# First full version: layernorm, gated recurrence and top-2 routed FFN in one hand-synchronised five-engine kernel using split float32r matmuls

A Trainium2 kernel in raw Bass, reviewed for correctness before it was run.

## The reference

~~~python
import numpy as np
import jax
import jax.numpy as jnp
def _softmax(x, axis=-1):
    return jax.nn.softmax(x, axis=axis)
def _gelu(x):
    return jax.nn.gelu(x, approximate=True)
def _silu(x):
    return jax.nn.silu(x)
def _sigmoid(x):
    return jax.nn.sigmoid(x)
def _layernorm(x, axis=-1, eps=1e-05):
    m = jnp.mean(x, axis=axis, keepdims=True)
    v = jnp.var(x, axis=axis, keepdims=True)
    return (x - m) / jnp.sqrt(v + eps)
def _scatter_add(tgt, idx, src, axis=0):
    return tgt.at[idx].add(src)
def _segment_sum(src, seg, n):
    return jax.ops.segment_sum(src, seg, n)
kernel_name = 'mk_recurrent_d1_jaxref_r2_0768df'
def setup_inputs(seed: int=0):
    np.random.seed(seed)
    _w = jnp.asarray
    def _L0_attn_setup():
        import jax, jax.numpy as jnp
        import numpy as np
        B, T, D, R = (8, 1024, 1024, 4)
        key = jax.random.key(seed)
        ks = jax.random.split(key, 9)
        u = jax.random.normal(ks[0], (B, T, D), dtype=jnp.float32)
        a = 3.0 + 0.2 * jax.random.uniform(ks[1], (D,), dtype=jnp.float32)
        b = 0.02 * jax.random.normal(ks[2], (D,), dtype=jnp.float32)
        c = 0.02 * jax.random.normal(ks[3], (D,), dtype=jnp.float32)
        d = 0.02 * jax.random.normal(ks[4], (D,), dtype=jnp.float32)
        gate_w = jax.random.normal(ks[5], (D, D), dtype=jnp.float32) / np.float32(np.sqrt(D))
        gate_b = jnp.zeros((D,), dtype=jnp.float32)
        d_lr_u = 0.02 * jax.random.normal(ks[6], (D, R), dtype=jnp.float32)
        d_lr_v = 0.02 * jax.random.normal(ks[7], (R, D), dtype=jnp.float32)
        return {'u': u, 'a': a, 'b': b, 'c': c, 'd': d, 'gate_w': gate_w, 'gate_b': gate_b, 'd_lr_u': d_lr_u, 'd_lr_v': d_lr_v}
    _L0_attn_in = _L0_attn_setup()
    def _L0_ffn_setup():
        import jax, jax.numpy as jnp
        import numpy as np
        TOP_K = 2
        key = jax.random.key(seed)
        ks = jax.random.split(key, 5)
        B, S, D, INTER, E = (4, 1024, 1024, 1024, 8)
        x = jax.random.normal(ks[0], (B, S, D), dtype=jnp.float32)
        w1 = jax.random.normal(ks[1], (INTER, D), dtype=jnp.float32) * (1.0 / np.sqrt(D))
        w3 = jax.random.normal(ks[2], (INTER, INTER), dtype=jnp.float32) * (1.0 / np.sqrt(INTER))
        w2 = jax.random.normal(ks[3], (D, INTER), dtype=jnp.float32) * (1.0 / np.sqrt(INTER))
        wr = jax.random.normal(ks[4], (E, D), dtype=jnp.float32) * (1.0 / np.sqrt(D))
        return {'x': x, 'w1': w1, 'w3': w3, 'w2': w2, 'wr': wr}
    _L0_ffn_in = _L0_ffn_setup()
    _d = {'L0_attn_u': _L0_attn_in['u'], 'L0_attn_a': _L0_attn_in['a'], 'L0_attn_b': _L0_attn_in['b'], 'L0_attn_c': _L0_attn_in['c'], 'L0_attn_d': _L0_attn_in['d'], 'L0_attn_gate_w': _L0_attn_in['gate_w'], 'L0_attn_gate_b': _L0_attn_in['gate_b'], 'L0_attn_d_lr_u': _L0_attn_in['d_lr_u'], 'L0_attn_d_lr_v': _L0_attn_in['d_lr_v'], 'L0_ffn_w1': _L0_ffn_in['w1'], 'L0_ffn_w3': _L0_ffn_in['w3'], 'L0_ffn_w2': _L0_ffn_in['w2'], 'L0_ffn_wr': _L0_ffn_in['wr']}
    _x0 = _d['L0_attn_u']
    _d['L0_attn_u'] = jax.random.normal(jax.random.fold_in(jax.random.key(seed), 1), (4, 1024, 1024), dtype=_x0.dtype)
    del _x0
    return _d
def reference(L0_attn_u, L0_attn_a, L0_attn_b, L0_attn_c, L0_attn_d, L0_attn_gate_w, L0_attn_gate_b, L0_attn_d_lr_u, L0_attn_d_lr_v, L0_ffn_w1, L0_ffn_w3, L0_ffn_w2, L0_ffn_wr):
    def _L0_attn_ref(u, a, b, c, d, gate_w, gate_b, d_lr_u, d_lr_v):
        import jax, jax.numpy as jnp
        import numpy as np
        B, T, D, R = (8, 1024, 1024, 4)
        Bs, Ts, Ds = u.shape
        rank = d_lr_u.shape[1]
        g = jax.nn.sigmoid(jnp.einsum('btd,ed->bte', u, gate_w) + gate_b)
        u_g = u * g
        aa = jnp.tanh(a)
        u_mean = jnp.mean(u_g, axis=1, keepdims=True)
        d_lr = u_mean @ d_lr_u @ d_lr_v / max(1.0, float(rank))
        d_eff = d + d_lr
        G = jnp.cumprod(jnp.broadcast_to(aa, (Ts, Ds)), axis=0)
        bu = b * u_g
        G_safe = G.at[0].set(jnp.maximum(G[0], 1e-06))
        z = bu / G_safe
        s = G * jnp.cumsum(z, axis=1)
        y = c * s + d_eff * u_g
        return y
    def _L0_ffn_ref(x, w1, w3, w2, wr):
        import jax, jax.numpy as jnp
        import numpy as np
        TOP_K = 2
        B, S, D = x.shape
        xr = x.reshape(-1, D)
        route_probs = jax.nn.softmax(xr @ wr.T, axis=-1)
        routes_k, indices_k = jax.lax.top_k(route_probs, TOP_K)
        gates = routes_k / jnp.sum(routes_k, axis=-1, keepdims=True)
        h = jax.nn.silu(xr @ w1.T)
        h = jax.nn.silu(h @ w3.T)
        h = h @ w2.T
        out = jnp.zeros_like(xr)
        for k in range(TOP_K):
            out = out.at[indices_k[:, k]].add(gates[:, k:k + 1] * h)
        return out.reshape(B, S, D)
    x = L0_attn_u
    xn = _layernorm(x, axis=-1)
    s = _L0_attn_ref(xn, L0_attn_a, L0_attn_b, L0_attn_c, L0_attn_d, L0_attn_gate_w, L0_attn_gate_b, L0_attn_d_lr_u, L0_attn_d_lr_v)
    g = _silu(_L0_ffn_ref(xn, L0_ffn_w1, L0_ffn_w3, L0_ffn_w2, L0_ffn_wr))
    x = x + s * g
    return x
_drawn_inputs = setup_inputs
def setup_inputs(seed=0):
    import zlib
    import numpy as np
    out = dict(_drawn_inputs(seed))
    spreads = {'L0_attn_gate_b': (0.0, 0.8)}
    factors = {'L0_attn_a': 8.0,
     'L0_attn_b': 8.0,
     'L0_attn_c': 8.0,
     'L0_attn_gate_w': 4.385,
     'L0_attn_d_lr_u': 8.0,
     'L0_attn_d_lr_v': 8.0,
     'L0_ffn_w1': 7.842,
     'L0_ffn_w3': 2.955,
     'L0_ffn_wr': 8.0}
    for name, (base, spread) in spreads.items():
        noise = np.random.default_rng([zlib.crc32(name.encode()), seed]).standard_normal(out[name].shape)
        drawn = base * np.exp(spread * noise) if base else spread * noise
        out[name] = jnp.asarray(drawn.astype(out[name].dtype))
    for name, factor in factors.items():
        out[name] = (out[name] * factor).astype(out[name].dtype)
    return out
~~~

## The kernel

A first version; none has passed the check yet.

The routed FFN scatters only into rows 0 to 7 and `silu(0)` is zero, so every other output row is a copy of `x`. The kernel streams 128-token tiles through a three-slot ring, normalises and transposes them, and runs the gate, W1 and W3 products as three float32r matmuls on high and low parts. Because W2 is linear, the gate-weighted sum over tokens is accumulated in two PSUM banks first, and W2 is applied once to the eight resulting rows. One shared step list drives the engines, so all of them walk the work in the same order.

~~~python
from contextlib import ExitStack
import concourse.bass as bass
from concourse import mybir
P = 128
D = 1024
KT = D // P
TOK = 4096
SEQ = 1024
CH = 512
NCH = TOK // CH
TPC = CH // P
E = 8
RANK = 4
EPS = 1e-5
SLOTS = 3
F32 = mybir.dt.float32
F32R = mybir.dt.float32r
U32 = mybir.dt.uint32
ALU = mybir.AluOpType
ACT = mybir.ActivationFunctionType
AX = mybir.AxisListType
CA, CB, CC, CD, CG, CU, CV, CW, CN = 0, 8, 16, 24, 32, 40, 72, 104, 168
class Waiter:
    def __init__(self, eng):
        self.eng = eng
        self.seen = {}
    def __call__(self, sem, value):
        if value > self.seen.get(id(sem), 0):
            self.seen[id(sem)] = value
            self.eng.wait_ge(sem, value)
def plan():
    visits = []
    for t in range(TPC):
        visits.append((t, "X", False))
    for t in range(TPC, 2 * TPC):
        visits.append((t, "H", False))
    for t in range(TPC, TOK // P):
        visits.append((t, "X", True))
    weights = [(m, k) for m in ("g", "w1", "w3", "w2") for k in range(KT)]
    groups, steps = [], []
    second = []
    def mm(*g):
        groups.append(g)
        steps.append(("MM", len(groups) - 1))
        if g[0] == "L2":
            second.append(len(groups) - 1)
    def s(*a):
        steps.append(a)
    s("XA", 0)
    for v in range(TPC):
        if v + 1 < TPC:
            s("XA", v + 1)
        s("XB", v)
        s("XT", v)
    for k in range(KT):
        s("W", k)
    for e in range(KT):
        if e == 0:
            s("XA", TPC)
        if e % 2 == 0:
            s("XB", TPC + e // 2)
            if e < 6:
                s("XA", TPC + e // 2 + 1)
        mm("G", 0, e)
        if e % 2 == 0:
            s("XT", TPC + e // 2)
        else:
            s("W", KT + e // 2)
    for e in range(KT):
        mm("G", 1, e)
        if e % 2 == 0:
            s("W", KT + 4 + e // 2)
    for c in range(NCH):
        nxt = 2 * TPC + c * TPC
        for f in range(KT):
            if f == KT - 1 and c + 1 < NCH:
                s("XA", nxt)
            mm("L1", c, f)
            if c == 0:
                s("W", 2 * KT + f)
                if f < 4:
                    s(f"AT{f}", 0)
            if f == 0 and c > 0:
                s("PH", 8 * c - 1)
            if f == 4:
                s("LG", c)
            if f == 5:
                s("RA", c)
            if f == 6:
                s("RB", c)
        for j in range(TPC):
            if c + 1 < NCH:
                s("XB", nxt + j)
                if j + 1 < TPC:
                    s("XA", nxt + j + 1)
            for h in range(2):
                mm("L2", c, j, h)
                if j + h > 0:
                    s("PH", 8 * c + 2 * j + h - 1)
                if h == 0 and c + 1 < NCH:
                    s("XT", nxt + j)
                if c + 1 == NCH:
                    s("W", 3 * KT + 2 * j + h)
                    if j == 2:
                        s("Y8", h)
    s("PH", 8 * NCH - 1)
    s("FIN", 0)
    return visits, weights, groups, second, steps
def program(nc, x, gwT, w1T, w3T, w2T, small, out):
    visits, weights, groups, second, steps = plan()
    gat = {g: n for n, g in enumerate(groups)}
    items = [(s[0], s[1]) for s in steps if s[0] in ("XA", "W")]
    ring_of = {it: n for n, it in enumerate(items)}
    w_dram = {"g": gwT, "w1": w1T, "w3": w3T, "w2": w2T}
    t_need = [2 * TPC] + [2 * TPC * (c + 2) for c in range(1, NCH)]
    with ExitStack() as ctx:
        def sb(name, shape, dt=F32):
            return ctx.enter_context(nc.sbuf_tensor(name, shape, dt))
        def sem(name):
            return ctx.enter_context(nc.semaphore(name))
        W1h, W1l = sb("W1h", [P, KT, D], F32R), sb("W1l", [P, KT, D], F32R)
        W3h, W3l = sb("W3h", [P, KT, D], F32R), sb("W3l", [P, KT, D], F32R)
        Xh, Xl = sb("Xh", [P, KT, CH], F32R), sb("Xl", [P, KT, CH], F32R)
        Hh, Hl = sb("Hh", [P, KT, CH], F32R), sb("Hl", [P, KT, CH], F32R)
        ring = sb("ring", [P, SLOTS, D])
        xn = sb("xn", [P, D])
        tmp = sb("tmp", [P, 2, CH])
        h2h, h2l = sb("h2h", [P, CH], F32R), sb("h2l", [P, CH], F32R)
        lg16 = sb("lg16", [16, CH])
        cst = sb("cst", [P, CN])
        ident = sb("ident", [P, P])
        ones = sb("ones", [P, P])
        two = sb("two", [16, E])
        iota = sb("iota", [P, E])
        wrr = sb("wrr", [P, KT, 2 * E], F32R)
        st = sb("st", [P, 2, 12])
        mv = sb("mv", [P, 2, 2])
        ve = sb("ve", [P, 2])
        rs = sb("rs", [P, 2])
        mhalf = sb("mhalf", [P, 1])
        L = sb("L", [P, TPC, E])
        m8 = sb("m8", [P, TPC, E])
        ix = sb("ix", [P, TPC, E], U32)
        ixf = sb("ixf", [P, TPC, 2])
        dl = sb("dl", [P, TPC])
        th = sb("th", [P, TPC])
        g12 = sb("g12", [P, 2, TPC])
        Pa = sb("Pa", [P, TPC, E])
        Pb = sb("Pb", [P, TPC, E])
        Pr = sb("Pr", [P, TPC, 2 * E], F32R)
        hb = sb("hb", [P, KT])
        aa = sb("aa", [P, KT])
        us = sb("us", [P, 2, KT])
        um = sb("um", [P, KT])
        pr = sb("pr", [P, KT, RANK])
        prs = sb("prs", [P, RANK])
        rr = sb("rr", [P, RANK])
        de = sb("de", [P, KT])
        ug8 = sb("ug8", [P, KT, E])
        Gt = sb("Gt", [P, KT, E])
        Gi = sb("Gi", [P, KT, E])
        y = sb("y", [P, KT, E])
        oh, ol = (h[:, 0:KT * E].rearrange("p (k e) -> p k e", e=E) for h in (h2h, h2l))
        main = [ctx.enter_context(nc.psum_tensor(f"main{i}", [P, CH], F32)) for i in range(3)]
        tb = [ctx.enter_context(nc.psum_tensor(f"tb{i}", [P, CH], F32)) for i in range(2)]
        lgp = ctx.enter_context(nc.psum_tensor("lgp", [P, CH], F32))
        acc = [ctx.enter_context(nc.psum_tensor(f"acc{i}", [P, CH], F32)) for i in range(2)]
        s_ld = [sem(f"s_ld{i}") for i in range(SLOTS)]
        s_st = [sem(f"s_st{i}") for i in range(SLOTS)]
        s_cp = sem("s_cp")
        s_cst = sem("s_cst")
        s_id = sem("s_id")
        s_po = sem("s_po")
        s_hb = sem("s_hb")
        s_wrh = sem("s_wrh")
        s_wr = sem("s_wr")
        s_dv = sem("s_dv")
        s_mv = sem("s_mv")
        s_rs = sem("s_rs")
        s_xn = sem("s_xn")
        s_T = sem("s_T")
        s_thi = sem("s_thi")
        s_tlo = sem("s_tlo")
        s_whi = sem("s_whi")
        s_wlo = sem("s_wlo")
        s_mm = sem("s_mm")
        s_ev = sem("s_ev")
        s_lo = sem("s_lo")
        s_ph = sem("s_ph")
        s_lg = sem("s_lg")
        s_lge = sem("s_lge")
        s_lgt = sem("s_lgt")
        s_lgc = sem("s_lgc")
        s_dl = sem("s_dl")
        s_th = sem("s_th")
        s_p = sem("s_p")
        s_um = sem("s_um")
        s_ra = sem("s_ra")
        s_att = sem("s_att")
        s_y = sem("s_y")
        s_yt = sem("s_yt")
        s_ye = sem("s_ye")
        s_x8 = sem("s_x8")
        s_f = sem("s_f")
        s_fa = sem("s_fa")
        s_fv = sem("s_fv")
        s_out = sem("s_out")
        NI, NV, NW = len(items), len(visits), len(weights)
        slot_of = [n % SLOTS for n in range(NI)]
        x8_slot, a16_slot, fin_slot = [(NI + i) % SLOTS for i in range(3)]
        a16 = ring[0:16, a16_slot, :]
        x8 = ring[0:E, x8_slot, :]
        fin = ring[0:E, fin_slot, :]
        y8 = xn[0:E, :]
        def loaded(wait, it):
            n = ring_of[it]
            wait(s_ld[n % SLOTS], 16 * (n // SLOTS + 1))
        def dest(v):
            t, where, _ = visits[v]
            hi, lo = (Xh, Xl) if where == "X" else (Hh, Hl)
            return hi, lo, (t % TPC) * P
        def w_dst(w):
            m, k = weights[w]
            hi, lo = (W1h, W1l) if m in ("w1", "w2") else (W3h, W3l)
            return hi[:, k, :], lo[:, k, :]
        def gate_x(c):
            return (Xh, Xl) if c == 0 else (Hh, Hl)
        block = ctx.enter_context(nc.Block())
        @block.sync
        def _(eng):
            wait = Waiter(eng)
            stored = [0] * SLOTS
            def store(n):
                kind, i = items[n]
                if kind != "XA" or not visits[i][2]:
                    return
                t = visits[i][0]
                loaded(wait, items[n])
                eng.dma_start(out[t * P:(t + 1) * P, :], ring[:, slot_of[n], :]).then_inc(s_st[slot_of[n]], 16)
                stored[slot_of[n]] += 16
            def free(n):
                if n < SLOTS:
                    return
                kind, i = items[n - SLOTS] if n - SLOTS < NI else (None, 0)
                if kind == "XA":
                    wait(s_xn, i + 1)
                    if stored[n % SLOTS]:
                        wait(s_st[n % SLOTS], stored[n % SLOTS])
                elif kind == "W":
                    wait(s_wlo, i + 1)
            for n in range(NI):
                free(n)
                kind, i = items[n]
                if kind == "XA":
                    t = visits[i][0]
                    src = x[t * P:(t + 1) * P, :]
                else:
                    m, k = weights[i]
                    src = w_dram[m][k * P:(k + 1) * P, :]
                eng.dma_start(ring[:, slot_of[n], :], src).then_inc(s_ld[slot_of[n]], 16)
                if n >= 1:
                    store(n - 1)
                if (kind, i) == ("W", 2 * KT - 1):
                    eng.dma_start(out[E:CH, :], x[E:CH, :]).then_inc(s_cp, 16)
            store(NI - 1)
            free(NI)
            eng.dma_start(x8, x[0:E, :]).then_inc(s_x8, 16)
            for h in range(2):
                wait(s_f, 2 + h)
                eng.dma_start(out[0:E, h * CH:(h + 1) * CH], fin[:, h * CH:(h + 1) * CH]).then_inc(s_out, 16)
            wait(s_cp, 16)
            for q in range(SLOTS):
                wait(s_st[q], stored[q])
            wait(s_out, 32)
        @block.gpsimd
        def _(eng):
            wait = Waiter(eng)
            eng.memset(ident[:, :], 0.0).then_inc(s_po, 1)
            eng.memset(ones[:, :], 1.0).then_inc(s_id, 1)
            eng.memset(two[:, :], 0.0).then_inc(s_po, 1)
            eng.memset(mhalf[:, :], -0.5).then_inc(s_po, 1)
            wait(s_po, 2)
            eng.affine_select(out=ident[:, :], in_=ident[:, :], compare_op=ALU.not_equal, fill=1.0,
                              base=0, pattern=[[-1, P]], channel_multiplier=1).then_inc(s_id, 1)
            eng.affine_select(out=two[:, :], in_=two[:, :], compare_op=ALU.not_equal, fill=1.0,
                              base=0, pattern=[[-1, E]], channel_multiplier=1).then_inc(s_po, 1)
            wait(s_po, 4)
            eng.affine_select(out=two[:, :], in_=two[:, :], compare_op=ALU.not_equal, fill=1.0,
                              base=-E, pattern=[[-1, E]], channel_multiplier=1).then_inc(s_id, 1)
            eng.iota(iota[:, :], pattern=[[1, E]], base=0, channel_multiplier=0,
                     allow_small_or_imprecise_dtypes=True).then_inc(s_id, 1)
            n = 4
            for v in range(NV):
                b = v % 2
                wait(s_mv, v + 1)
                eng.tensor_scalar(ve[:, b:b + 1], mv[:, b, 1:2], EPS, None, ALU.add).then_inc(s_po, 1)
                n += 1
                wait(s_po, n)
                eng.tensor_tensor(rs[:, b:b + 1], ve[:, b:b + 1], mhalf[:, :], ALU.pow).then_inc(s_rs, 1)
        @block.scalar
        def _(eng):
            wait = Waiter(eng)
            eng.dma_start(cst[:, :], small).then_inc(s_cst, 16)
            wait(s_cst, 16)
            eng.activation(hb[:, :], cst[:, CG:CG + KT], ACT.Copy, scale=0.5).then_inc(s_hb, 1)
            eng.activation(aa[:, :], cst[:, CA:CA + KT], ACT.Tanh).then_inc(s_hb, 1)
            eng.activation(wrr[:, :, 0:E], cst[:, CW:CW + KT * E].rearrange("p (k e) -> p k e", e=E),
                           ACT.Copy).then_inc(s_wrh, 1)
            for kind, i in steps:
                if kind == "W":
                    m, k = weights[i]
                    loaded(wait, (kind, i))
                    if m == "w3":
                        wait(s_mm, gat[("G", 1, KT - 1)] + 1)
                    if m == "w2":
                        wait(s_mm, gat[("L1", NCH - 1, KT - 1)] + 1)
                    eng.activation(w_dst(i)[0], ring[:, slot_of[ring_of[(kind, i)]], :], ACT.Copy).then_inc(s_whi, 1)
                elif kind == "XT":
                    hi, lo, t0 = dest(i)
                    for h in range(2):
                        wait(s_T, 2 * i + h + 1)
                        eng.activation(hi[:, 4 * h:4 * h + 4, t0:t0 + P],
                                       tb[h][:, :].rearrange("p (k t) -> p k t", t=P), ACT.Copy).then_inc(s_thi, 1)
                elif kind == "MM":
                    g = groups[i]
                    wait(s_mm, i + 1)
                    if i >= 2:
                        wait(s_lo, i - 1)
                    ps = main[i % 3][:, :]
                    if g[0] == "G":
                        e = g[2]
                        wait(s_hb, 1)
                        eng.activation(tmp[:, i % 2, :], ps, ACT.Tanh, bias=hb[:, e:e + 1], scale=0.5).then_inc(s_ev, 1)
                        continue
                    eng.activation(tmp[:, i % 2, :], ps, ACT.Silu)
                    if g[0] == "L1":
                        hi = Hh[:, g[2], :]
                    else:
                        hi = h2h[:, :]
                        wait(s_ph, second.index(i))
                    eng.activation(hi, ps, ACT.Silu).then_inc(s_ev, 1)
                elif kind == "LG":
                    wait(s_lg, i + 1)
                    eng.activation(lg16[:, :], lgp[0:16, :], ACT.Copy).then_inc(s_lge, 1)
                elif kind == "RB":
                    wait(s_dl, i + 1)
                    eng.activation(th[:, :], dl[:, :], ACT.Tanh, scale=0.5).then_inc(s_th, 1)
                elif kind == "Y8":
                    wait(s_yt, i + 1)
                    eng.activation(y8[:, i * CH:(i + 1) * CH], lgp[0:E, :], ACT.Copy).then_inc(s_ye, 1)
                elif kind == "FIN":
                    wait(s_ph, 8 * NCH)
                    wait(s_wlo, NW)
                    eng.activation(a16[:, 0:CH], acc[0][0:16, :], ACT.Copy).then_inc(s_fa, 1)
                    wait(s_f, 1)
                    eng.activation(oh, lgp[:, 0:KT * E].rearrange("p (k e) -> p k e", e=E),
                                   ACT.Copy).then_inc(s_fa, 1)
                    for h in range(2):
                        wait(s_mm, len(groups) + h + 1)
                        eng.activation(tmp[0:E, h, :], main[h][0:E, :], ACT.Silu).then_inc(s_fa, 1)
        @block.tensor
        def _(eng):
            wait = Waiter(eng)
            wait(s_id, 4)
            def three(ps, sh, sl, mh, ml, first, last):
                eng.matmul(ps, sh, mh, start=first, stop=False)
                eng.matmul(ps, sh, ml, start=False, stop=False)
                return eng.matmul(ps, sl, mh, start=False, stop=last)
            for kind, i in steps:
                if kind == "XT":
                    wait(s_xn, i + 1)
                    for h in range(2):
                        if i >= 1:
                            wait(s_tlo, 2 * i + h - 1)
                        for q in range(4):
                            k = 4 * h + q
                            mm = eng.transpose(tb[h][:, q * P:(q + 1) * P], xn[:, k * P:(k + 1) * P], ident[:, :])
                        mm.then_inc(s_T, 1)
                elif kind == "MM":
                    g = groups[i]
                    ps = main[i % 3][:, :]
                    if i >= 3:
                        wait(s_ev, i - 2)
                    if g[0] == "G":
                        wait(s_tlo, 2 * TPC * (g[1] + 1))
                    elif g[0] == "L1":
                        wait(s_tlo, t_need[g[1]])
                    for k in range(KT):
                        first, last = k == 0, k == KT - 1
                        if g[0] == "G":
                            mh, ml = gate_x(g[1])
                            e = g[2]
                            wait(s_wlo, k + 1)
                            mm = three(ps, W3h[:, k, e * P:(e + 1) * P], W3l[:, k, e * P:(e + 1) * P],
                                       mh[:, k, :], ml[:, k, :], first, last)
                        elif g[0] == "L1":
                            f = g[2]
                            wait(s_wlo, KT + k + 1)
                            mm = three(ps, W1h[:, k, f * P:(f + 1) * P], W1l[:, k, f * P:(f + 1) * P],
                                       Xh[:, k, :], Xl[:, k, :], first, last)
                        else:
                            c, j, h = g[1:]
                            wait(s_wlo, 2 * KT + k + 1)
                            wait(s_lo, gat[("L1", c, k)] + 1)
                            mm = three(ps, Hh[:, k, j * P:(j + 1) * P], Hl[:, k, j * P:(j + 1) * P],
                                       W3h[:, k, h * CH:(h + 1) * CH], W3l[:, k, h * CH:(h + 1) * CH], first, last)
                    mm.then_inc(s_mm, 1)
                elif kind == "PH":
                    c, j, h = groups[second[i]][1:]
                    wait(s_p, c + 1)
                    wait(s_lo, second[i] + 1)
                    eng.matmul(acc[h][0:16, :], Pr[:, j, :], h2h[:, :], start=(i < 2), stop=False)
                    eng.matmul(acc[h][0:16, :], Pr[:, j, :], h2l[:, :], start=False,
                               stop=(i >= 8 * NCH - 2)).then_inc(s_ph, 1)
                elif kind == "AT1":
                    wait(s_um, 1)
                    eng.matmul(lgp[:, 0:RANK], ones[:, :], prs[:, :], start=True, stop=True).then_inc(s_ra, 1)
                elif kind == "LG":
                    wait(s_wr, 1)
                    wait(s_att, 1)
                    if i >= 1:
                        wait(s_lgc, i)
                    for k in range(KT):
                        eng.matmul(lgp[0:16, :], wrr[:, k, :], Xh[:, k, :], start=(k == 0), stop=False)
                        mm = eng.matmul(lgp[0:16, :], wrr[:, k, :], Xl[:, k, :], start=False, stop=(k == KT - 1))
                    mm.then_inc(s_lg, 1)
                elif kind == "RA":
                    wait(s_lge, i + 1)
                    for j in range(TPC):
                        mm = eng.matmul(lgp[:, j * E:(j + 1) * E], lg16[:, j * P:(j + 1) * P], two[:, :],
                                        start=True, stop=True)
                    mm.then_inc(s_lgt, 1)
                elif kind == "Y8":
                    wait(s_y, 1)
                    wait(s_lgc, NCH)
                    if i:
                        wait(s_ye, i)
                    for q in range(4):
                        mm = eng.matmul(lgp[0:E, q * P:(q + 1) * P], y[:, 4 * i + q, :], ident[:, :],
                                        start=True, stop=True)
                    mm.then_inc(s_yt, 1)
                elif kind == "FIN":
                    wait(s_fa, 1)
                    wait(s_fv, 1)
                    wait(s_ye, 2)
                    for k in range(KT):
                        mm = eng.matmul(lgp[:, k * E:(k + 1) * E], a16[:, k * P:(k + 1) * P], two[:, :],
                                        start=True, stop=True)
                    mm.then_inc(s_f, 1)
                    wait(s_ev, len(groups))
                    wait(s_fa, 2)
                    wait(s_wlo, NW)
                    for h in range(2):
                        ps = main[h][0:E, :]
                        cols = slice(h * CH, (h + 1) * CH)
                        for k in range(KT):
                            eng.matmul(ps, oh[:, k, :], W1h[:, k, cols], start=(k == 0), stop=False)
                            eng.matmul(ps, oh[:, k, :], W1l[:, k, cols], start=False, stop=False)
                        wait(s_fv, 2)
                        for k in range(KT):
                            mm = eng.matmul(ps, ol[:, k, :], W1h[:, k, cols], start=False, stop=(k == KT - 1))
                        mm.then_inc(s_mm, 1)
        @block.vector
        def _(eng):
            wait = Waiter(eng)
            count = [0]
            def link(ins):
                count[0] += 1
                ins.then_inc(s_dv, 1)
                wait(s_dv, count[0])
            def tt(o, a, b, op):
                return eng.tensor_tensor(o, a, b, op)
            wait(s_wrh, 1)
            tt(wrr[:, :, E:2 * E], cst[:, CW:CW + KT * E].rearrange("p (k e) -> p k e", e=E),
               wrr[:, :, 0:E].bitcast(F32), ALU.subtract).then_inc(s_wr, 1)
            def attention():
                wait(s_ra, 1)
                link(eng.tensor_copy(rr[:, :], lgp[:, 0:RANK]))
                dv = cst[:, CV:CV + KT * RANK].rearrange("p (k r) -> p k r", r=RANK)
                link(tt(pr[:, :, :], dv, rr[:, :].unsqueeze(1).to_broadcast([P, KT, RANK]), ALU.mult))
                link(eng.tensor_reduce(de[:, :], pr[:, :, :], AX.X, ALU.add))
                link(eng.scalar_tensor_tensor(de[:, :], de[:, :], 1.0 / max(1.0, float(RANK)), cst[:, CD:CD + KT],
                                              ALU.mult, ALU.add))
                wait(s_hb, 2)
                link(eng.tensor_copy(Gt[:, :, 0], aa[:, :]))
                for t in range(1, E):
                    link(tt(Gt[:, :, t], Gt[:, :, t - 1], aa[:, :], ALU.mult))
                link(eng.tensor_copy(Gi[:, :, :], Gt[:, :, :]))
                link(eng.tensor_scalar(Gi[:, :, 0], Gt[:, :, 0], 1e-6, None, ALU.max))
                link(eng.reciprocal(Gi[:, :, :], Gi[:, :, :]))
                def col(c0):
                    return cst[:, c0:c0 + KT].unsqueeze(2).to_broadcast([P, KT, E])
                link(tt(y[:, :, :], ug8[:, :, :], col(CB), ALU.mult))
                link(tt(y[:, :, :], y[:, :, :], Gi[:, :, :], ALU.mult))
                for t in range(1, E):
                    link(tt(y[:, :, t], y[:, :, t], y[:, :, t - 1], ALU.add))
                link(tt(y[:, :, :], y[:, :, :], Gt[:, :, :], ALU.mult))
                link(tt(y[:, :, :], y[:, :, :], col(CC), ALU.mult))
                link(tt(ug8[:, :, :], ug8[:, :, :], de[:, :].unsqueeze(2).to_broadcast([P, KT, E]), ALU.mult))
                tt(y[:, :, :], y[:, :, :], ug8[:, :, :], ALU.add).then_inc(s_y, 1)
            for kind, i in steps:
                if kind == "XA":
                    b = i % 2
                    src = ring[:, slot_of[ring_of[(kind, i)]], :]
                    loaded(wait, (kind, i))
                    eng.bn_stats(st[:, b, 0:6], src[:, 0:CH])
                    link(eng.bn_stats(st[:, b, 6:12], src[:, CH:D]))
                    eng.bn_aggr(mv[:, b, :], st[:, b, :]).then_inc(s_mv, 1)
                elif kind == "XB":
                    b = i % 2
                    wait(s_rs, i + 1)
                    if i:
                        wait(s_T, 2 * i)
                    eng.tensor_scalar(xn[:, :], ring[:, slot_of[ring_of[("XA", i)]], :], mv[:, b, 0:1], rs[:, b:b + 1],
                                      ALU.subtract, ALU.mult).then_inc(s_xn, 1)
                elif kind == "XT":
                    hi, lo, t0 = dest(i)
                    for h in range(2):
                        wait(s_thi, 2 * i + h + 1)
                        tt(lo[:, 4 * h:4 * h + 4, t0:t0 + P], tb[h][:, :].rearrange("p (k t) -> p k t", t=P),
                           hi[:, 4 * h:4 * h + 4, t0:t0 + P].bitcast(F32), ALU.subtract).then_inc(s_tlo, 1)
                elif kind == "W":
                    wait(s_whi, i + 1)
                    hi, lo = w_dst(i)
                    tt(lo, ring[:, slot_of[ring_of[(kind, i)]], :], hi.bitcast(F32), ALU.subtract).then_inc(s_wlo, 1)
                elif kind == "MM":
                    g = groups[i]
                    if g[0] == "G":
                        c, e = g[1:]
                        hi, lo = gate_x(c)
                        wait(s_tlo, 2 * TPC * (c + 1))
                        link(tt(lgp[:, :], hi[:, e, :].bitcast(F32), lo[:, e, :].bitcast(F32), ALU.add))
                        wait(s_ev, i + 1)
                        ins = eng.scalar_tensor_tensor(lgp[:, :], tmp[:, i % 2, :], 1.0, lgp[:, :], ALU.add, ALU.mult,
                                                       accum_out=us[:, c, e:e + 1])
                        ins.then_inc(s_lo, 1)
                        wait(s_lo, i + 1)
                        if c == 0:
                            link(eng.tensor_scalar(ug8[:, e, :], lgp[:, 0:E], 0.5, None, ALU.mult))
                        continue
                    wait(s_ev, i + 1)
                    hi, lo = (Hh[:, g[2], :], Hl[:, g[2], :]) if g[0] == "L1" else (h2h[:, :], h2l[:, :])
                    tt(lo, tmp[:, i % 2, :], hi.bitcast(F32), ALU.subtract).then_inc(s_lo, 1)
                elif kind == "AT0":
                    link(tt(um[:, :], us[:, 0, :], us[:, 1, :], ALU.add))
                    link(eng.tensor_scalar(um[:, :], um[:, :], 0.5 / SEQ, None, ALU.mult))
                    du = cst[:, CU:CU + KT * RANK].rearrange("p (k r) -> p k r", r=RANK)
                    link(tt(pr[:, :, :], du, um[:, :].unsqueeze(2).to_broadcast([P, KT, RANK]), ALU.mult))
                    eng.tensor_reduce(prs[:, :], pr[:, :, :].rearrange("p k r -> p r k"), AX.X, ALU.add).then_inc(s_um, 1)
                elif kind == "AT2":
                    attention()
                    tt(um[:, :], um[:, :], um[:, :], ALU.mult).then_inc(s_att, 1)
                elif kind == "RA":
                    wait(s_lgt, i + 1)
                    eng.tensor_copy(L[:, :, :], lgp[:, 0:TPC * E].rearrange("p (j e) -> p j e", e=E)).then_inc(s_lgc, 1)
                    wait(s_lgc, i + 1)
                    for j in range(TPC):
                        ins = eng.max(m8[:, j, :], L[:, j, :])
                    link(ins)
                    for j in range(TPC):
                        eng.max_index(ix[:, j, :], m8[:, j, :], L[:, j, :])
                    tt(dl[:, :], m8[:, :, 0], m8[:, :, 1], ALU.subtract).then_inc(s_dl, 1)
                    wait(s_dl, i + 1)
                    link(eng.tensor_copy(ixf[:, :, :], ix[:, :, 0:2]))
                elif kind == "RB":
                    wait(s_th, i + 1)
                    eng.tensor_scalar(g12[:, 0, :], th[:, :], 0.5, 0.5, ALU.mult, ALU.add)
                    link(eng.tensor_scalar(g12[:, 1, :], th[:, :], -0.5, 0.5, ALU.mult, ALU.add))
                    for j in range(TPC):
                        for r, o in ((0, Pa), (1, Pb)):
                            ins = eng.tensor_scalar(o[:, j, :], iota[:, :], ixf[:, j, r:r + 1], g12[:, r, j:j + 1],
                                                    ALU.is_equal, ALU.mult)
                    link(ins)
                    link(tt(Pa[:, :, :], Pa[:, :, :], Pb[:, :, :], ALU.add))
                    link(eng.tensor_copy(Pr[:, :, 0:E], Pa[:, :, :]))
                    tt(Pr[:, :, E:2 * E], Pa[:, :, :], Pr[:, :, 0:E].bitcast(F32), ALU.subtract).then_inc(s_p, 1)
                elif kind == "FIN":
                    wait(s_ph, 8 * NCH)
                    eng.tensor_copy(a16[:, CH:D], acc[1][0:16, :]).then_inc(s_fv, 1)
                    wait(s_fa, 2)
                    tt(ol, lgp[:, 0:KT * E].rearrange("p (k e) -> p k e", e=E), oh.bitcast(F32),
                       ALU.subtract).then_inc(s_fv, 1)
                    wait(s_x8, 16)
                    for h in range(2):
                        cols = slice(h * CH, (h + 1) * CH)
                        wait(s_fa, 3 + h)
                        link(tt(fin[:, cols], tmp[0:E, h, :], y8[:, cols], ALU.mult))
                        tt(fin[:, cols], fin[:, cols], x8[:, cols], ALU.add).then_inc(s_f, 1)
def kernel(**inputs):
    import numpy as np
    import concourse.bacc as bacc
    from concourse.bass_utils import run_bass_kernel_spmd
    nc = bacc.Bacc("TRN2", target_bir_lowering=False, num_devices=1, dynamic_dma_scratch_size=1024)
    t = {k: np.asarray(v) for k, v in inputs.items()}
    def rows(v):
        return np.ascontiguousarray(v.reshape(KT, P, -1).transpose(1, 0, 2).reshape(P, -1))
    small = np.concatenate(
        [rows(t["L0_attn_" + n]) for n in ("a", "b", "c", "d", "gate_b", "d_lr_u")]
        + [rows(t["L0_attn_d_lr_v"].T), rows(t["L0_ffn_wr"].T)], axis=1)
    arrays = {
        "x": np.ascontiguousarray(t["L0_attn_u"].reshape(TOK, D)),
        "gwT": np.ascontiguousarray(t["L0_attn_gate_w"].T),
        "w1T": np.ascontiguousarray(t["L0_ffn_w1"].T),
        "w3T": np.ascontiguousarray(t["L0_ffn_w3"].T),
        "w2T": np.ascontiguousarray(t["L0_ffn_w2"].T),
        "small": np.ascontiguousarray(small),
    }
    args = [nc.dram_tensor(n, a.shape, mybir.dt.from_np(a.dtype), kind="ExternalInput").ap() for n, a in arrays.items()]
    out = nc.dram_tensor("out", (TOK, D), F32, kind="ExternalOutput").ap()
    program(nc, *args, out)
    r = run_bass_kernel_spmd(nc, [arrays], core_ids=[0])
    return r.results[0]["out"].reshape(t["L0_attn_u"].shape)
~~~

## The check

The check is the build for the chip, then a run in the instruction-level simulator with its race detector on. The run must end, and the outputs must be finite and agree with the reference within bounds. The ways it can end:

A. it passes
B. a data race: two accesses to the same memory (SBUF, PSUM or DRAM) that nothing orders, a PSUM bank conflict among them
C. a semaphore race: a wait that different increments can meet, or an increment or clear that is not ordered with a wait and can change what the wait sees
D. deadlock or hang: instructions wait on each other for ever, whether the build finds the cycle, the simulator stops, or the run times out
E. NaN or inf turns up in an output or on the way
F. wrong values: finite, but they differ from the reference by more than the check allows
G. a read of memory that was never written or still holds another tile's data, or an access out of bounds
H. the build refuses the kernel: no space, an operand or instruction that the hardware rules do not allow, or a check of the builder such as low-precision accumulation
I. the chip stops the program with an error

## The review, before the run

**Space.** This place deserves the least trust.
- The four weight tensors take 131,072 bytes per partition and X/H take 65,536. `ring`, `xn`, `tmp`, `h2h`/`h2l` and `lg16` bring the sum to 223,232.
- The small tensors, rounded to 32 bytes each, bring it to 228,160.
- The Trainium skill's SBUF page gives 224 KiB active. If `dynamic_dma_scratch_size=1024` is charged per partition, 228,352 remain, which leaves 192 bytes. Coarser rounding or large builder constants would overflow.
- PSUM is exactly eight banks: three `main`, two `tb`, `lgp`, two `acc`.

**Ring.**
- `free(n)` waits for `s_xn` or `s_wlo` of item n-3, and for that slot's store. `s_ld` and `s_st` are per slot, so one transfer is in flight on each.
- With 36 XA and 32 W items, NI = 68. The tail slots are x8=2, a16=0, fin=1, last holding W29, W30 and W31.
- `x8` waits for `s_wlo` 30. Scalar waits for `s_wlo` NW before writing `a16`. Vector writes `fin` behind `s_fa` 3, which scalar raises after that wait.

**PSUM.**
- `main[i % 3]`: tensor waits `s_ev, i - 2`, so group i-3 has been evacuated.
- `tb[h]`: tensor waits `s_tlo, 2 * i + h - 1`, the same half of the previous visit. Vector reads after scalar through `s_thi`.
- `lgp` changes owner through `s_um`, `s_ra`, `s_att`, `s_lg`, `s_lge`, `s_lgt`, `s_lgc`, then `s_yt`/`s_ye`, then `s_f`/`s_fa`. No two engines hold it unordered.
- `acc[h]` starts only at PH 0 and 1 and has its own bank, so no other start clears its bits. The Trainium skill's PSUM page makes that the condition for accumulation. Single-shot matmuls packed into one bank never accumulate.

**SBUF reuse.**
- `tmp[:, i % 2]` is guarded by `wait(s_lo, i - 1)`, and `h2h` by `wait(s_ph, second.index(i))`.
- `xn` waits for both transpose halves, `s_T, 2 * i`.
- Xh is rewritten after `s_T`, which follows all L1 and LG matmuls of the old chunk. Hh at group 16+f waits `s_lo` 15+f, past its gate read in group 8+f.
- `Pr` for the next chunk is written after `s_lgt`, which follows the last PH of the old chunk on tensor.
- `rs` and `mv` alternate, and XA(v+2) always follows XB(v).

**Same-engine dependences.** The Trainium skill's VectorE page says in-order issue does not make read-after-write safe. Each such chain on vector goes through `link` or an explicit wait, including `bn_stats` to `bn_aggr`, `max` to `max_index`, `ix` to `ixf`, and the in-place `y` chain. GpSimd uses `s_po`, whose first four increments match `n = 4`. Scalar waits on `s_hb`.

**Counts and progress.**
- There are 144 groups, 64 PH steps and 36 visits. `t_need` is 8, 24, 32 and so on, matching visits 0–3, 8–11, 12–15.
- L2 evacuation n waits for PH n-1, which tensor issues directly after MM n and which needs only older vector work. No cycle appears.
- `s_f` has two producers. Vector's increments follow `s_fa` 2, which follows scalar's wait on `s_f` 1, so each value has one meaning.
- The FIN handshake closes: `s_fa` 1 and `s_fv` 1, `s_f` 1, `s_fa` 2, `s_fv` 2, then `s_mm`.

**Maths.**
- Gate weights have partition d and column e. The half-angle tanh equals sigmoid, and the 0.5 enters both `ug8` and `um`.
- `two` adds the hi and lo rows. Top-2 gates are `0.5 ± 0.5 tanh(dl/2)`, the renormalised softmax.
- Only the lo×lo product is dropped in `three`.
- The recurrence follows the reference, including the 1e-6 floor at t=0.
- Output rows 8–511, 512–4095 and 0–7 are written once each.

**Remaining doubts.** `accum_out` on `scalar_tensor_tensor` must sum rather than fold with `mult`, or `us` is wrong. `bn_aggr` takes a flat `[P, 12]` operand. GpSimd must accept `ALU.pow` in `tensor_tensor`. The final Silu sees arguments in the thousands and must saturate cleanly. No line contradicts these uses.

A 0.66, B 0.06, C 0.03, D 0.03, E 0.02, F 0.07, G 0.02, H 0.10, I 0.01

Forecast: A

## The result

The version passed the check.

## Why

The version built, ended and agreed with the reference. No variant is shown, so every slip named below is not run.

**Space.** The review's count comes to 228,160 bytes per partition, with 192 bytes left if 1,024 are charged for DMA scratch. The pass shows that the kernel fits. It does not show the allocator's rounding or the true margin.

**Ring.** Item n may load only after item n-3 is released: `wait(s_xn, i + 1)` for a token tile, plus its store if it has one, or `wait(s_wlo, i + 1)` for a weight slice. Progress also needs the release of n-3 to come before the first use of n in the step list.
- The first mixed stretch is XA4, XA5, W8, XA6, W9. XA6 needs XB4, and W9 needs XB5. Both steps come earlier in the list.
- At the end of chunk 0 the items are W22, XA8, W23, XA9, XA10. XA9 needs W22 and XA10 needs XB8, both earlier.
- Running XA one visit further ahead could leave a load waiting for a step behind its own use.

**PSUM banks.**
- For group i, tensor waits `s_ev, i - 2`, which counts the evacuation of group i-3, the last user of `main[i % 3]`. One count less would let the matmul write a bank that scalar still reads.
- `wait(s_tlo, 2 * i + h - 1)` counts exactly half h of visit i-1 in `tb[h]`.
- `acc[h]` starts only where `start=(i < 2)` holds, and each has a bank to itself. Each spans all 512 columns of its bank, so the two could not share one on the same partitions. With two narrower sums on disjoint columns of one bank and 32-partition quadrant, the start of the second would clear the bits of the first, and the first sum's next matmul would overwrite it: on a chip, wrong values and no error.

**lgp.** It serves as gate scratch, low-rank row, logits, transposes, y and the final sums. `s_um`, `s_ra`, `s_att`, `s_lg`, `s_lge`, `s_lgt`, `s_lgc`, `s_yt`, `s_ye`, `s_f` and `s_fa` pass it from owner to owner. Without `wait(s_att, 1)`, the first logits matmuls could start before vector has copied `rr` out.

**Reused SBUF.**
- In the L2 groups `h2h` is rewritten only after `wait(s_ph, second.index(i))`, so PH n-1 has read it; FIN rewrites it after `wait(s_ph, 8 * NCH)`. In the L2 groups `h2l` follows through `s_ev`; in FIN vector itself waits for `s_ph, 8 * NCH`.
- `Hh[:, f, :]` in chunk 0 is written after `s_mm` 17+f, past all 16 gate groups on tensor, and after `s_lo` 15+f, past vector's gate read. Later chunks follow the older L2 reads in tensor's order.
- XA(v+2) comes after XB(v), and its `link` wait comes before `bn_aggr`, so `mv` and `rs` are not overwritten early.

**Two producers of s_f.** Tensor gives value 1. Vector's two increments come after `s_fa` 2, which scalar gives only after `wait(s_f, 1)`. Each value therefore has one source.

**Numbers.** `three` keeps three of the four hi/lo products, and the logits keep all four. Only rows 0 to 7 receive routed sums, and every other row is a copy of `x`.

**Not settled.** The pass fits `accum_out` being a sum. With `us` wrong, only `d_lr` in eight rows would change, and the bounds are not printed, so this support is indirect. How close the result came to the bounds is not shown either.

## On a chip

No chip run is shown: float32r rounding, `Silu` and `Tanh` at large arguments, and the GpSimd `pow` could give other values there than in the simulator, and close second and third logits could then route differently. The first `Silu` into `tmp` carries no increment of its own, so vector relies on the next activation's `s_ev` covering that write too. Both points rest on the code; nothing shown measures either.

## The review in hindsight

The forecast was right. What decided it was counting each wait against the buffer's last user: `s_ev, i - 2` against `main[i % 3]`, `2 * i + h - 1` against `tb[h]`, and the chain of owners of `lgp`. The space sum was carried to 192 bytes and kept open with a 0.10 chance for H, which suits an allocator whose rounding is not printed.

There are two real gaps.
- "No cycle appears" followed a trace of the L2/PH pair, and the FIN handshake was traced after it. The three-slot ring was checked for overwriting but not for progress. Laying the item order beside the step order would have closed that.
- "which tensor issues directly after MM n" is inexact for the first L2 group of chunks 1 to 7. There PH `8 * c - 1` follows L1 group f = 0, well before MM n. The conclusion stands, because that PH waits only for `s_p` and `s_lo` counts that are raised by steps earlier in the list.

The review's Hh line covers vector's gate read only. Tensor's reads of Hh are also ordered, through `s_mm`.

The doubts about `accum_out`, `bn_aggr` and `pow` were rightly left as doubts, since no line of the kernel defines them. The pass shows that the build accepts these forms.

## What to carry to other kernels

When several engines follow one shared step list, check each rotating buffer twice: that the wait counts the buffer's last user, and that the release of the old item comes before the first use of the new one in the list, or at least is not held, directly or through other engines, behind that use. Give an accumulation that stays open across other work its own PSUM bank, because a start elsewhere in that bank clears its written bits on every 32-partition quadrant that the starting matmul writes. Where two engines raise one semaphore and a wait is for the first engine's count alone, show that the second cannot raise it until that count has been reached.
